# A change to a kernel

A Trainium2 kernel in Tile for eight cores. Each change is traced through the code before it is run; then its result is given, and at the end why.

## The inputs

From the reference program:

~~~python
kernel_name = 'mk_seq_postln_d1_jaxref_r8_83b021'
~~~

The reference program's inputs, by name, type and shape, before any split over the cores:

~~~text
L0_attn_embeddings: bfloat16 [8, 512, 128]
L0_attn_W_Q: bfloat16 [128, 128]
L0_attn_W_K: bfloat16 [128, 128]
L0_attn_W_V: bfloat16 [128, 128]
L0_ffn_gate_w: bfloat16 [128, 8]
L0_ffn_gate_b: bfloat16 [8]
L0_ffn_w1: bfloat16 [8, 128, 512]
L0_ffn_b1: bfloat16 [8, 512]
L0_ffn_w2: bfloat16 [8, 512, 128]
L0_ffn_b2: bfloat16 [8, 128]
L0_ffn_ln_g: bfloat16 [128]
L0_ffn_ln_b: bfloat16 [128]
~~~

## The kernel

This version passes the check below.

~~~python
import concourse.bass as bass
import concourse.tile as tile
from concourse import mybir
from concourse.libnrt import (
    PhysicalAddress,
    get_dma_mask_from_physical,
    logical_to_physical_core_id,
)
F32 = mybir.dt.float32
BF16 = mybir.dt.bfloat16
ALU = mybir.AluOpType
ACT = mybir.ActivationFunctionType
AX = mybir.AxisListType
ET = mybir.EngineType
NEG = -1.0e30
EPS = 1e-5
TEMP = 0.9
def input_shard_spec():
    return {"L0_attn_embeddings": (("core_a", "core_b", "hbm"), None, None)}
def _bcast(ap, parts):
    a = ap.unsqueeze(0)
    return a.broadcast_to([parts, *a.shape[1:]])
def kernel(tc, ins, outs):
    nc = tc.nc
    V, S, T, G = nc.vector, nc.scalar, nc.tensor, nc.gpsimd
    emb = ins["L0_attn_embeddings"]
    out = outs[0]
    scale = 1.0 / float(128.0) ** 0.5
    with (
        tc.sbuf_pool(name="const", bufs=1) as cp,
        tc.sbuf_pool(name="work", bufs=4) as wk,
        tc.sbuf_pool(name="hid", bufs=6) as hp,
        tc.psum_pool(name="ps", bufs=1) as ps,
    ):
        uid = [0]
        def bank(n):
            uid[0] += 1
            return ps.tile([128, 512], F32, name=f"b{uid[0]}", offset=2048 * n)
        def bankh(n):
            uid[0] += 1
            return ps.tile([128, 1024], BF16, name=f"b{uid[0]}", offset=2048 * n)
        def big(n):
            uid[0] += 1
            return ps.tile([128, 2, 512], F32, name=f"b{uid[0]}", offset=4096 * n)
        x_sb = cp.tile([128, 4, 128], BF16, name="x_sb")
        wq = cp.tile([128, 128], BF16, name="wq")
        wk_ = cp.tile([128, 128], BF16, name="wk")
        wva = cp.tile([128, 144], BF16, name="wva")
        gw = cp.tile([128, 8], BF16, name="gw")
        gb = cp.tile([128, 8], BF16, name="gb")
        w1 = cp.tile([128, 8, 512], BF16, name="w1")
        w1p = cp.tile([128, 8, 512], BF16, name="w1p")
        w2 = cp.tile([128, 8, 4, 128], BF16, name="w2")
        b2 = cp.tile([128, 2, 128], BF16, name="b2")
        lng = cp.tile([128, 128], BF16, name="lng")
        lnb = cp.tile([128, 128], BF16, name="lnb")
        w1d = ins["L0_ffn_w1"]
        w2d = ins["L0_ffn_w2"]
        def load_w1(es):
            nc.sync.dma_start(out=w1[:, es], in_=w1d[es].rearrange("e d f -> d e f"))
        def load_w2(es):
            nc.sync.dma_start(out=w2[:, es], in_=w2d[es].rearrange("e (p q) d -> p e q d", q=4))
        V.memset(b2[:], 0.0)
        x_pr = cp.tile([128, 2, 2, 128], BF16, name="x_pr")
        nc.sync.dma_start(out=x_pr[:], in_=emb[0].rearrange("(a p c) d -> p a c d", a=2, c=2))
        nc.sync.dma_start(out=wq[:], in_=ins["L0_attn_W_Q"][:, :])
        nc.sync.dma_start(out=wk_[:], in_=ins["L0_attn_W_K"][:, :])
        nc.sync.dma_start(out=wva[:, 0:128], in_=ins["L0_attn_W_V"][:, :])
        nc.sync.dma_start(out=gw[:], in_=ins["L0_ffn_gate_w"][:, :])
        nc.sync.dma_start(out=x_sb[:], in_=emb[0].rearrange("(c p) d -> p c d", p=128))
        load_w1(slice(0, 1))
        row = cp.tile([128, 8, 512], BF16, name="row")
        def load_row(es):
            nc.sync.dma_start(out=row[:, es], in_=_bcast(w1d[es, 127, :], 128))
        load_row(slice(0, 3))
        for es in (slice(1, 3), slice(3, 6)):
            if es.start > 1:
                load_row(es)
            load_w1(es)
            if es.start == 1:
                nc.sync.dma_start(out=gb[:], in_=_bcast(ins["L0_ffn_gate_b"][:], 128))
        load_w1(slice(6, 8))
        nc.sync.dma_start(out=w1p[127:128].rearrange("o e f -> o (e f)"),
                          in_=ins["L0_ffn_b1"][:, :].rearrange("e f -> (e f)").unsqueeze(0))
        load_w2(slice(0, 2))
        load_row(slice(6, 8))
        load_w2(slice(2, 4))
        load_w2(slice(4, 8))
        for k in range(2):
            nc.sync.dma_start(out=b2[8 * k:8 * k + 8, k], in_=ins["L0_ffn_b2"][:, :])
        nc.sync.dma_start(out=lnb[:], in_=_bcast(ins["L0_ffn_ln_b"][:], 128))
        nc.sync.dma_start(out=lng[:], in_=_bcast(ins["L0_ffn_ln_g"][:], 128))
        gath = [cp.tile([128, 7, 128], BF16, name=f"gath{c}") for c in range(4)]
        groups = [list(range(8))]
        with (
            tc.collective(replica_groups=groups, shared_outs=[g[:] for g in gath], sems=4) as cc,
            tc.manual_schedule(engines={ET.PE, ET.Activation, ET.DVE, ET.Pool}),
        ):
            recv = cc.sems
            negones = cp.tile([128, 128], BF16, name="negones")
            V.memset(negones[:], -1.0)
            ident = cp.tile([128, 128], BF16, name="ident")
            V.memset(ident[:], 0.0)
            dummy = cp.tile([128, 1], F32, name="dummy")
            V.memset(dummy[:], 0.0)
            S.activation(dummy[:], dummy[:], ACT.Exp)
            G.affine_select(out=ident[:], in_=ident[:], compare_op=ALU.not_equal, fill=1.0,
                            base=0, pattern=[[-1, 128]], channel_multiplier=1)
            wide = negones[:].unsqueeze(1).broadcast_to([128, 2, 128])
            wt = bank(7)
            def warm(k, wt=wt):
                for _ in range(k):
                    T.matmul(wt[:, 0:256].rearrange("p (a b) -> p a b", b=128), negones[:], wide)
            warm(8)
            maskq = cp.tile([128, 128], BF16, name="maskq")
            V.memset(maskq[:], 0.0)
            G.affine_select(out=maskq[:], in_=maskq[:], compare_op=ALU.is_ge, fill=NEG,
                            base=0, pattern=[[-1, 128]], channel_multiplier=1)
            epst = cp.tile([128, 1], F32, name="epst")
            V.memset(epst[:], EPS)
            pbs = cp.tile([128, 2, 128], BF16, name="pbs")
            V.memset(pbs[:], 0.0)
            ones = cp.tile([128, 128], BF16, name="ones")
            V.memset(ones[:], 1.0)
            mhalf = cp.tile([128, 1], F32, name="mhalf")
            V.memset(mhalf[:], -0.5)
            va = cp.tile([128, 4, 137], BF16, name="va")
            V.memset(va[:, :, 136:137], 1.0)
            x1b = cp.tile([128, 4, 128], BF16, name="x1b")
            V.memset(x1b[:, :, 127:128], 1.0)
            tieb = cp.tile([128, 8], F32, name="tieb")
            for e in range(8):
                V.memset(tieb[:, e:e + 1], -1e-6 * e)
            xt = cp.tile([128, 512], BF16, name="xt")
            qt = cp.tile([128, 512], BF16, name="qt")
            kt = cp.tile([128, 512], BF16, name="kt")
            for a in range(2):
                xt_ps = bankh(a)
                hs = slice(a * 256, a * 256 + 256)
                for b in range(2):
                    T.transpose(xt_ps[:, b * 128:(b + 1) * 128], x_pr[:, a, b, :], ident[:])
                (S.copy if a == 0 else V.tensor_copy)(
                    xt[:, hs].rearrange("d (p c) -> d p c", c=2), xt_ps[:, 0:256].rearrange("d (c p) -> d p c", c=2))
            warm(2)
            for a in range(2):
                hs = slice(a * 256, a * 256 + 256)
                q_ps = bank(2 + 2 * a)
                T.matmul(q_ps[:, 0:256], wq[:], xt[:, hs])
                S.activation(qt[:, hs], q_ps[:, 0:256], ACT.Copy, scale=scale)
                k_ps = bank(3 + 2 * a)
                T.matmul(k_ps[:, 0:256], wk_[:], xt[:, hs])
                V.tensor_copy(kt[:, hs], k_ps[:, 0:256])
            xe = cp.tile([128, 4, 136], F32, name="xe")
            G.tensor_copy(xe[:, :, 0:128], x_sb[:])
            sp = [None] * 4
            nm = [wk.tile([128, 1], F32, name="nm") for _ in range(4)]
            pq = [wk.tile([128, 512], BF16, name="pq") for _ in range(4)]
            pt = [wk.tile([128, 512], BF16, name="pt") for _ in range(4)]
            def s_mm(i, n):
                k = (i + 1) * 128
                sp[i] = bank(n)[:, 0:k]
                T.matmul(sp[i], qt[:, i * 128:(i + 1) * 128], kt[:, 0:k], start=True, stop=False)
                T.matmul(sp[i][:, k - 128:k], ident[:], maskq[:], start=False, stop=True)
                V.tensor_reduce(nm[i][:], sp[i], AX.X, ALU.max, negate=True)
            def exps(i):
                S.activation(pq[i][:, 0:(i + 1) * 128], sp[i], ACT.Exp, bias=nm[i][:])
            def p_t(i, n):
                tp = bankh(n)
                for j in range(i + 1):
                    js = slice(j * 128, (j + 1) * 128)
                    T.transpose(tp[:, js], pq[i][:, js], ident[:])
                return lambda: V.tensor_copy(pt[i][:, 0:(i + 1) * 128], tp[:, 0:(i + 1) * 128])
            w1q = w1p[:].rearrange("d e (p q) -> d e q p", q=4)
            wvt_ps = bankh(6)
            T.transpose(wvt_ps[:, 0:128], wva[:, 0:128], ident[:])
            wvt = cp.tile([128, 128], BF16, name="wvt")
            S.copy(wvt[:], wvt_ps[:, 0:128])
            G.tensor_copy(wva[:, 136:144], gw[:])
            s_mm(0, 0)
            exps(0)
            s_mm(1, 1)
            sm_ps = bank(6)
            T.matmul(sm_ps[:, 0:8], wvt[:], gw[:])
            T.matmul(sm_ps[:, 8:16], ones[:], gw[:])
            S.copy(wva[:, 128:136], sm_ps[:, 0:8])
            csgb = cp.tile([128, 16], F32, name="csgb")
            S.copy(csgb[:, 0:8], sm_ps[:, 8:16])
            def sub(e, eng=G):
                eng.tensor_tensor(w1p[0:127, e, :], w1[0:127, e, :], row[0:127, e, :], ALU.subtract)
            sub(0)
            exps(1)
            s_mm(2, 2)
            def vproj(a):
                v_ps = bank(6 + a)
                for b in range(2):
                    c = 2 * a + b
                    T.matmul(v_ps[:, b * 144:b * 144 + 144], xt[:, c * 128:(c + 1) * 128], wva[:])
                v3 = v_ps[:, 0:288].rearrange("p (b n) -> p b n", b=2)
                S.copy(va[:, 2 * a:2 * a + 2, 0:136], v3[:, :, 0:136])
                S.copy(xe[:, 2 * a:2 * a + 2, 128:136], v3[:, :, 136:144])
            vproj(0)
            cp0 = p_t(0, 4)
            cp0()
            s_mm(3, 3)
            exps(2)
            vproj(1)
            y = cp.tile([128, 4, 136], F32, name="y")
            mv = cp.tile([128, 4, 2], F32, name="mv")
            rstd = cp.tile([128, 4], F32, name="rstd")
            x1T = cp.tile([128, 4, 128], BF16, name="x1T")
            logit = cp.tile([128, 4, 8], F32, name="logit")
            m8 = cp.tile([128, 4, 8], F32, name="m8")
            p = cp.tile([128, 4, 8], F32, name="p")
            acc = cp.tile([128, 4, 128], F32, name="acc")
            xb = cp.tile([128, 4, 128], F32, name="xb")
            op = [None] * 4
            def pv(i, n):
                op[i] = bank(n)
                for j in range(i + 1):
                    T.matmul(op[i][:, 0:137], pt[i][:, j * 128:(j + 1) * 128], va[:, j, :],
                             start=(j == 0), stop=(j == i))
            def ln1(i):
                V.scalar_tensor_tensor(y[:, i, :], xe[:, i, :], op[i][:, 136:137], op[i][:, 0:136],
                                       ALU.mult, ALU.add)
                er2 = wk.tile([128, 1], F32, name="er2")
                V.tensor_scalar(er2[:], op[i][:, 136:137], EPS, op[i][:, 136:137], ALU.mult, ALU.mult)
                yield
                bs = wk.tile([128, 6], F32, name="bs")
                V.bn_stats(bs[:], y[:, i, 0:128])
                yield
                V.bn_aggr(mv[:, i, :], bs[:])
                yield
                ve = wk.tile([128, 1], F32, name="ve")
                V.tensor_scalar(ve[:], mv[:, i, 1:2], er2[:], None, ALU.add)
                G.tensor_tensor(rstd[:, i:i + 1], ve[:], mhalf[:], ALU.pow)
                yield
                V.tensor_scalar(x1b[:, i, 0:127], y[:, i, 0:127], mv[:, i, 0:1], rstd[:, i:i + 1],
                                ALU.subtract, ALU.mult)
                yield
            x1tp = {}
            def x1t_copy(i, copy):
                copy(x1T[:, i, :], x1tp[i][:, 0:128])
            def x1t_mm(i, n, copy):
                x1tp[i] = tp = bankh(n)
                T.transpose(tp[:, 0:128], x1b[:, i, :], ident[:])
                if copy is not None:
                    x1t_copy(i, copy)
            def gate(a, n0, n1):
                t2 = slice(2 * a, 2 * a + 2)
                sh = [128, 2, 8]
                cs = csgb[:, 0:8].unsqueeze(1).broadcast_to(sh)
                gbb = csgb[:, 8:16].unsqueeze(1).broadcast_to(sh)
                lg = logit[:, t2, :]
                V.tensor_tensor(lg, cs, mv[:, t2, 0:1].broadcast_to(sh), ALU.mult)
                yield
                V.tensor_tensor(lg, y[:, t2, 128:136], lg, ALU.subtract)
                yield
                V.tensor_tensor(lg, lg, rstd[:, t2].unsqueeze(2).broadcast_to(sh), ALU.mult)
                yield
                V.tensor_tensor(lg, lg, gbb, ALU.add)
                yield
                for i in (2 * a, 2 * a + 1):
                    V.max(m8[:, i, :], logit[:, i, :])
                yield
                nb = wk.tile([128, 2], F32, name="nb")
                V.tensor_tensor(nb[:], m8[:, t2, 0], m8[:, t2, 1], ALU.add)
                kp = wk.tile(sh, F32, name="kp")
                V.tensor_tensor(kp[:], lg, m8[:, t2, 1:2].broadcast_to(sh), ALU.is_ge)
                yield
                z = wk.tile(sh, F32, name="z")
                V.scalar_tensor_tensor(z[:], lg, 2.0, nb[:].unsqueeze(2).broadcast_to(sh), ALU.mult, ALU.subtract)
                if a:
                    yield
                th = wk.tile(sh, F32, name="th")
                S.activation(th[:], z[:], ACT.Tanh, scale=0.5 / TEMP)
                yield
                V.tensor_scalar(th[:], th[:], 0.5, 0.5, ALU.mult, ALU.add)
                yield
                V.tensor_tensor(p[:, t2, :], kp[:], th[:], ALU.mult)
                pb = pbs[:, a, :]
                V.tensor_tensor(pb[:, 0:16].rearrange("p (a e) -> p a e", a=2), kp[:], th[:], ALU.mult)
                yield
                tp = bankh(n0)
                T.transpose(tp[:, 0:128], pb, ident[:])
                pT = wk.tile([128, 128], BF16, name="pT")
                (V.tensor_copy if a == 0 else S.copy)(pT[:], tp[:, 0:128])
                yield
                bp = bank(n1)
                T.matmul(bp[:, 0:256], pT[:], b2[:].rearrange("k a d -> k (a d)"))
                bpv = bp[:, 0:256].rearrange("p (a d) -> p a d", a=2)
                if a == 0:
                    V.tensor_tensor(acc[:, t2, :], bpv, acc[:, t2, :], ALU.add)
                else:
                    S.copy(acc[:, t2, :], bpv)
                yield
            def resid(i):
                G.tensor_scalar(xb[:, i, :], y[:, i, 0:128], mv[:, i, 0:1], rstd[:, i:i + 1], ALU.subtract, ALU.mult)
                G.tensor_tensor(xb[:, i, :], xb[:, i, :], lnb[:], ALU.add)
            w1q = w1p[:].rearrange("d e (p q) -> d e q p", q=4)
            hps, hsb = {}, {}
            def ffn1(i, a, n):
                for b in range(2):
                    h_ps = bank(2 * n + b)
                    for f in range(4):
                        T.matmul(h_ps[:, f * 128:(f + 1) * 128], w1q[:, 2 * a + b, f, :], x1T[:, i, :])
                    h = hp.tile([128, 512], BF16, name="h")
                    S.activation(h[:], h_ps[:], ACT.Gelu)
                    hsb[i, a, b] = h
            yb = {}
            def ffn2(i, a, n, n2=None):
                y_ps = bank(n)
                yb[i, a] = ys = [y_ps[:, 0:128], y_ps[:, 128:256] if n2 is None else bank(n2)[:, 0:128]]
                for b in range(2):
                    e = 2 * a + b
                    h = hsb[i, a, b]
                    for f in range(4):
                        T.matmul(ys[b], h[:, f * 128:(f + 1) * 128], w2[:, e, f, :],
                                 start=(f == 0), stop=(f == 3))
            acc2 = cp.tile([128, 128], F32, name="acc2")
            def combine(i, a, g=None):
                for b in range(2):
                    e = 2 * a + b
                    dst = acc2[:] if i == 3 and b else acc[:, i, :]
                    if (e == 0 and i < 2) or (e == 1 and i == 3):
                        V.tensor_scalar(dst, yb[i, a][b], p[:, i, e:e + 1], None, ALU.mult)
                    else:
                        V.scalar_tensor_tensor(dst, yb[i, a][b], p[:, i, e:e + 1], dst, ALU.mult, ALU.add)
                    if b == 0 and g is not None:
                        go(g)
            def moments(src):
                bs = wk.tile([128, 6], F32, name="bs")
                V.bn_stats(bs[:], src)
                yield
                mv2 = wk.tile([128, 2], F32, name="mv2")
                V.bn_aggr(mv2[:], bs[:])
                yield
                return mv2
            def rsqrt(mv2):
                ve = wk.tile([128, 1], F32, name="ve")
                G.tensor_scalar(ve[:], mv2[:, 1:2], EPS, None, ALU.add)
                rs2 = wk.tile([128, 1], F32, name="rs2")
                G.tensor_tensor(rs2[:], ve[:], mhalf[:], ALU.pow)
                return rs2
            def finish(i):
                t = wk.tile([128, 128], F32, name="t")
                u = wk.tile([128, 128], F32, name="u")
                res = wk.tile([128, 128], BF16, name="res")
                if i < 3:
                    mv2 = yield from moments(acc[:, i, :])
                    rs2 = rsqrt(mv2)
                    V.scalar_tensor_tensor(u[:], acc[:, i, :], mv2[:, 0:1], lng[:], ALU.subtract, ALU.mult)
                    yield
                    V.scalar_tensor_tensor(t[:], u[:], rs2[:], xb[:, i, :], ALU.mult, ALU.add)
                    yield
                    mv3 = yield from moments(t[:])
                    rs3 = rsqrt(mv3)
                    yield
                    (V if i == 0 else G).tensor_scalar(res[:], t[:], mv3[:, 0:1], rs3[:], ALU.subtract, ALU.mult)
                else:
                    mv2 = yield from moments(acc[:, i, :])
                    sg = wk.tile([128, 1], F32, name="sg")
                    S.activation(sg[:], mv2[:, 1:2], ACT.Sqrt, bias=epst[:])
                    V.scalar_tensor_tensor(u[:], acc[:, i, :], mv2[:, 0:1], lng[:], ALU.subtract, ALU.mult)
                    e2 = wk.tile([128, 1], F32, name="e2")
                    V.tensor_scalar(e2[:], mv2[:, 1:2], EPS, EPS, ALU.add, ALU.mult)
                    V.scalar_tensor_tensor(t[:], xb[:, i, :], sg[:], u[:], ALU.mult, ALU.add)
                    mv3 = yield from moments(t[:])
                    sg3 = wk.tile([128, 1], F32, name="sg3")
                    S.activation(sg3[:], mv3[:, 1:2], ACT.Sqrt, bias=e2[:])
                    rs3 = wk.tile([128, 1], F32, name="rs3")
                    V.reciprocal(rs3[:], sg3[:])
                    V.tensor_scalar(res[:], t[:], mv3[:, 0:1], rs3[:], ALU.subtract, ALU.mult)
                ts = slice(i * 128, (i + 1) * 128)
                for arm in tc.SwitchCoreId([ET.Pool, ET.SP], n=256):
                    rank = arm.logical % 8
                    base = arm.logical - rank
                    if rank:
                        dst = logical_to_physical_core_id(base, arm.node_id_4)
                        pa = PhysicalAddress.from_phys(dst, node_id=arm.node_id_4)
                        cc.remote_dma(
                            gath[i][:, rank - 1], res[:], remote_sem=recv[i], pid=pa.pnc, routing_id=pa.rid,
                            dma_engine_mask=get_dma_mask_from_physical(arm.pa.phys, dst),
                        )
                    else:
                        cc.wait_entry_barrier(synchronizes=[gath[i][:]])
                        nc.sync.dma_start(out=out[0, ts], in_=res[:])
                        inc = sum(
                            get_dma_mask_from_physical(
                                logical_to_physical_core_id(base + k, arm.node_id_4), arm.pa.phys
                            ).bit_count()
                            for k in range(1, 8)
                        )
                        cc.wait_inc(recv[i], inc, acquire=[gath[i][:]])
                        nc.sync.dma_start(out=out[1:8, ts].rearrange("r p d -> p r d"), in_=gath[i][:])
                yield
            def run(*gens):
                live = list(gens)
                while live:
                    for g in list(live):
                        if next(g, g) is g:
                            live.remove(g)
            def some(queue, k):
                while queue and k:
                    if next(queue[0], queue) is queue:
                        queue.pop(0)
                    else:
                        k -= 1
            L = [ln1(i) for i in range(4)]
            def go(g, k=1):
                for _ in range(k):
                    next(g, None)
            exps(3)
            S.activation(dummy[:], dummy[:], ACT.Gelu)
            pv(0, 6)
            cp1 = p_t(1, 5)
            go(L[0], 2)
            cp1()
            cp2 = p_t(2, 4)
            pv(1, 7)
            cp3 = p_t(3, 5)
            go(L[0], 2)
            sub(1, V)
            go(L[1], 2)
            go(L[0])
            warm(4, bank(1))
            x1t_mm(0, 2, None)
            warm(4, bank(1))
            go(L[1], 2)
            x1t_copy(0, V.tensor_copy)
            ffn1(0, 0, 0)
            G.tensor_tensor(csgb[:, 8:16], gb[:], tieb[:], ALU.add)
            cp2()
            go(L[1])
            pv(2, 6)
            x1t_mm(1, 3, V.tensor_copy)
            ffn1(1, 0, 1)
            cp3()
            pv(3, 7)
            sub(2, V)
            for e in range(3, 6):
                sub(e)
            g0, g1 = gate(0, 4, 4), gate(1, 4, 4)
            go(g0)
            go(L[2])
            go(g0)
            go(L[2])
            go(g0)
            go(L[3])
            go(g0, 2)
            go(L[2])
            go(g0)
            go(L[3])
            ffn1(0, 1, 0)
            go(L[2])
            go(g0)
            go(L[3], 2)
            go(g1, 2)
            sub(6)
            sub(7)
            ffn2(0, 0, 5)
            go(g0, 2)
            combine(0, 0, g1)
            ffn1(1, 1, 1)
            ffn2(1, 0, 6)
            go(L[2])
            combine(1, 0, g1)
            ffn1(0, 2, 0)
            ffn2(0, 1, 7)
            go(g0)
            combine(0, 1, L[3])
            go(g1)
            ffn1(1, 2, 1)
            ffn2(1, 1, 5)
            x1t_mm(2, 4, V.tensor_copy)
            combine(1, 1, g1)
            go(g1)
            ffn1(0, 3, 0)
            go(g1)
            ffn2(0, 2, 6)
            go(g0)
            combine(0, 2, g1)
            ffn1(1, 3, 1)
            ffn2(1, 2, 7)
            x1t_mm(3, 4, V.tensor_copy)
            combine(1, 2, g1)
            for i in range(4):
                resid(i)
            F = [finish(i) for i in range(4)]
            ffn1(2, 0, 0)
            ffn2(0, 3, 5)
            go(g1)
            combine(0, 3)
            ffn1(2, 1, 1)
            ffn2(1, 3, 6)
            go(g1)
            go(F[0])
            combine(1, 3, F[0])
            ffn1(2, 2, 0)
            ffn2(2, 0, 7)
            go(F[0])
            go(F[1])
            combine(2, 0, F[1])
            ffn1(2, 3, 1)
            ffn2(2, 1, 5)
            go(F[0])
            go(F[1])
            combine(2, 1, F[0])
            ffn1(3, 0, 0)
            ffn2(2, 2, 6)
            go(F[0])
            go(F[1])
            combine(2, 2, F[1])
            go(F[0])
            ffn1(3, 1, 1)
            ffn2(2, 3, 7)
            go(F[1], 2)
            combine(2, 3, F[0])
            ffn1(3, 2, 0)
            ffn2(3, 0, 5)
            go(F[2])
            combine(3, 0, F[2])
            go(F[2])
            ffn1(3, 3, 1)
            S.activation(dummy[:], dummy[:], ACT.Sqrt)
            ffn2(3, 1, 6)
            go(F[1])
            combine(3, 1)
            ffn2(3, 2, 7)
            combine(3, 2, F[2])
            ffn2(3, 3, 5, 4)
            combine(3, 3, F[2])
            V.tensor_tensor(acc[:, 3, :], acc[:, 3, :], acc2[:], ALU.add)
            go(F[3])
            go(F[2], 2)
            go(F[3], 2)
            go(F[2], 9)
            go(F[3], 20)
~~~

## The check

Each version is built for the chip and then run in the instruction-level simulator with its race detector on. The run must end, and the outputs must be finite and agree with the reference within bounds. A version can fail by a data race, a semaphore race, a deadlock, NaN or inf, wrong values, a read of memory that it has not written, or a refusal by the build. The simulator fills memory that was never written with NaN and refuses most reads of bytes that still belong to an earlier tile. Tile gives a tile its slot at its first write; tiles of one tag take their slots in the order in which the code first writes them, while other ready work may be reordered; a deadlock over slots is found when the kernel is built. The race detector takes semaphore waits and drains, with what follows from them, as order. Queue order serves between TensorE's matmuls and transposes, except in the row-tile case below; on another engine it does not order a compute instruction's write after an earlier compute instruction's read, whatever the distance. It also counts as data races, when nothing orders them, two engines on one PSUM bank and 32-partition quadrant, reads included; two matmuls from different row tiles of one tiling mode into one bank and quadrant; and two Pool instructions in which different Q7 cores both read or both write the same 16 partitions, the cores being counted from each operand's start partition. A wait on an engine's compute instruction covers its earlier compute instructions. Most reads of SBUF or PSUM bytes last written under another tensor's name are refused, padding included.

## Change 1, to the kernel above

~~~diff
--- before.py
+++ after.py
@@ -72,13 +72,12 @@
         row = cp.tile([128, 8, 512], BF16, name="row")
         def load_row(es):
             nc.sync.dma_start(out=row[:, es], in_=_bcast(w1d[es, 127, :], 128))
+        nc.sync.dma_start(out=gb[:], in_=_bcast(ins["L0_ffn_gate_b"][:], 128))
         load_row(slice(0, 3))
         for es in (slice(1, 3), slice(3, 6)):
             if es.start > 1:
                 load_row(es)
             load_w1(es)
-            if es.start == 1:
-                nc.sync.dma_start(out=gb[:], in_=_bcast(ins["L0_ffn_gate_b"][:], 128))
         load_w1(slice(6, 8))
         nc.sync.dma_start(out=w1p[127:128].rearrange("o e f -> o (e f)"),
                           in_=ins["L0_ffn_b1"][:, :].rearrange("e f -> (e f)").unsqueeze(0))
@@ -187,6 +186,7 @@
             S.copy(csgb[:, 0:8], sm_ps[:, 8:16])
             def sub(e, eng=G):
                 eng.tensor_tensor(w1p[0:127, e, :], w1[0:127, e, :], row[0:127, e, :], ALU.subtract)
+            G.tensor_tensor(csgb[:, 8:16], gb[:], tieb[:], ALU.add)
             sub(0)
             exps(1)
             s_mm(2, 2)
@@ -298,8 +298,8 @@
                 G.tensor_tensor(xb[:, i, :], xb[:, i, :], lnb[:], ALU.add)
             w1q = w1p[:].rearrange("d e (p q) -> d e q p", q=4)
             hps, hsb = {}, {}
-            def ffn1(i, a, n):
-                for b in range(2):
+            def ffn1(i, a, n, bs=(0, 1)):
+                for b in bs:
                     h_ps = bank(2 * n + b)
                     for f in range(4):
                         T.matmul(h_ps[:, f * 128:(f + 1) * 128], w1q[:, 2 * a + b, f, :], x1T[:, i, :])
@@ -424,46 +424,51 @@
             go(L[0])
             warm(4, bank(1))
             x1t_mm(0, 2, None)
-            warm(4, bank(1))
-            go(L[1], 2)
+            warm(3, bank(1))
+            go(L[1])
+            sub(2)
+            go(L[1])
             x1t_copy(0, V.tensor_copy)
-            ffn1(0, 0, 0)
-            G.tensor_tensor(csgb[:, 8:16], gb[:], tieb[:], ALU.add)
+            ffn1(0, 0, 0, (0,))
+            g0, g1 = gate(0, 4, 4), gate(1, 4, 4)
+            go(g0)
             cp2()
+            go(g0)
             go(L[1])
+            x1t_mm(1, 3, None)
+            ffn1(0, 0, 0, (1,))
             pv(2, 6)
-            x1t_mm(1, 3, V.tensor_copy)
+            go(g0)
+            x1t_copy(1, V.tensor_copy)
             ffn1(1, 0, 1)
-            cp3()
-            pv(3, 7)
-            sub(2, V)
             for e in range(3, 6):
                 sub(e)
-            g0, g1 = gate(0, 4, 4), gate(1, 4, 4)
+            go(g0)
+            cp3()
             go(g0)
             go(L[2])
-            go(g0)
-            go(L[2])
-            go(g0)
-            go(L[3])
             go(g0, 2)
-            go(L[2])
-            go(g0)
-            go(L[3])
+            pv(3, 7)
             ffn1(0, 1, 0)
             go(L[2])
-            go(g0)
-            go(L[3], 2)
-            go(g1, 2)
-            sub(6)
-            sub(7)
+            go(L[3])
+            go(L[2])
+            go(L[3])
+            go(L[2])
+            go(L[3])
+            go(g0)
+            go(L[3])
             ffn2(0, 0, 5)
-            go(g0, 2)
+            go(g1)
+            go(g0)
+            go(g1)
             combine(0, 0, g1)
             ffn1(1, 1, 1)
             ffn2(1, 0, 6)
             go(L[2])
             combine(1, 0, g1)
+            sub(6)
+            sub(7, V)
             ffn1(0, 2, 0)
             ffn2(0, 1, 7)
             go(g0)
~~~

### Trace

1. The diff, hunk by hunk.
 - Hunk 1: the `gb` DMA moves ahead of `load_row(slice(0, 3))`. It touches `gb` [128,8] and the sync queue.
 - Hunk 2: the Pool add into `csgb[:, 8:16]` moves ahead of `sub(0)`. It reads `gb` and `tieb`.
 - Hunk 3: `ffn1` gains `bs=(0, 1)`, selecting which half runs. It touches banks 2n and 2n+1 and the `h` tag.
 - Hunk 4: calls are reordered. One warm matmul goes, `sub(2)` moves to Pool and `sub(7)` to Vector, the copy for `x1t_mm(1, 3, ...)` is split off, and the `g0`, `g1`, `L` steps, `cp3` and `pv(3,7)` shift.

2. `gb` and `csgb`. Does the earlier add read anything unwritten? The `gb` DMA is issued before the collective block, and `V.memset(tieb[:, e:e + 1], -1e-6 * e)` covers all 8 columns before the projections. The output is columns 8:16, while `S.copy(csgb[:, 0:8], ...)` writes columns 0:8, so the ranges are disjoint. `csgb` is allocated just above the add. All operands are SBUF, so Pool may take them. The first reader of `csgb[:, 8:16]` is step 4 of `gate`, which comes later. The DMA waits on no compute, so Pool cannot be caught in a cycle through it. Closed.

3. `ffn1` with `bs`. `bs` is a parameter local to `ffn1`; the `bs` tiles in `ln1` and `moments` are locals there. `ffn1(0, 0, 0, (0,))` writes bank 0 and `hsb[0,0,0]`; `ffn1(0, 0, 0, (1,))` writes bank 1 and `hsb[0,0,1]`. Both precede `ffn2(0, 0, 5)`. Bank 1 was last held by the `warm` tiles, which nobody reads, and bank 0 by `sp[0]`, read by `nm` and `exps(0)` earlier. First writes of `h` run in the order (0,0,0), (0,0,1), (1,0,0), (1,0,1), (0,1,0), (0,1,1): six tiles in six slots. The seventh comes with `ffn1(1, 1, 1)`, emitted after `ffn2(0, 0, 5)` read the first two. No slot cycle.

4. The `ln1` steps. They are 1 `y`/`er2`, 2 `bn_stats`, 3 `bn_aggr`, 4 `ve` and the pow, 5 `x1b`.
 - L[0] has all five before `x1t_mm(0, 2, None)`.
 - L[1] has 1 and 2, then `go(L[1])` = 3, `sub(2)`, `go(L[1])` = 4, and 5 just before `x1t_mm(1, 3, None)`. So the transpose reads a written `x1b[:, 1]`.
 - L[2] takes 1 after `pv(2, 6)`, then 2, 3, 4 around L[3], and 5 before `combine(1, 0, g1)`.
 - L[3] takes 1 after `pv(3, 7)`, then 2, 3, 4, and 5 inside `combine(0, 1, L[3])`.
 The old code had also spent four steps of each by that point, so every later `go` lands on the same step. `bs`, `ve` and `er2` each get four tiles in four slots here.

5. The `gate` steps for `g0`. The first `go(g0)` needs `mv[:, 0:2]`: L[1] step 3 is emitted earlier. The second reads `y` columns 128:136 for tiles 0 and 1, written in steps 1. The third needs `rstd[:, 0:2]`: L[1]'s Pool pow is earlier. The fourth needs `csgb[:, 8:16]`, closed above. The fifth is `V.max`; `go(g0, 2)` gives 6 and 7 (`kp`, `z`, tanh), then 8 alone, then 9, which writes `p`. `combine(0, 0, g1)`, reading `p[:, 0, 0:1]`, follows. Nine steps are spent, as with 1+1+1+2+1+1+2 before, so step 10 is still the `go(g0)` after `ffn2(0, 1, 7)`.

6. The steps for `g1`. Step 1 needs `mv` of tiles 2 and 3: L[3] step 3 precedes it. Step 2 needs `y` for both, done. Step 3 sits inside `combine(0, 0, g1)` and needs `rstd[:, 2:4]`: the order `go(L[3])` (3), `go(g0)`, `go(L[3])` (4), `ffn2(0, 0, 5)` puts L[3]'s pow earlier. Step 4 is in `combine(1, 0, g1)`. The count is three after the first `combine`, as before.

7. PSUM banks. Could a pinned tile be overwritten before its last reader, or wait on a reader queued behind its successor?
 - Bank 2: `x1tp[0]` is copied by `x1t_copy(0, ...)` long before `ffn1(1, 0, 1)`.
 - Bank 3: `x1tp[1]` is now copied after `pv(2, 6)` and the third `g0` step, still before `ffn1(1, 0, 1)` takes bank 3; the transpose's earlier neighbours on TensorE use banks 0, 1 and 6.
 - Bank 4: `cp2()` drains it before the gate's transpose.
 - Bank 5: `p_t(3, 5)` is drained by `cp3()`, now later, but before `ffn2(0, 0, 5)`.
 - Bank 6: `op[0]` is read by L[0] step 1 before `pv(2, 6)`; `op[2]` by L[2] step 1 before `ffn2(1, 0, 6)`.
 - Bank 7: `op[1]` is read before `pv(3, 7)`; `op[3]` by L[3] step 1 before `ffn2(0, 1, 7)`.
 Each successor's first write is emitted after its predecessor's last access, so program-ordered queues form no cycle. Each bank passes between engines through a producer and consumer, which Tile joins with semaphores; the Trainium skill's PSUM page warns that two engines on one bank and quadrant collide even for reads, and no moved line adds such a concurrent reader.

8. Attention inputs. `pv(2, 6)` needs `pt[2]`: `cp2()` is emitted two `go`s earlier. `pv(3, 7)` needs `pt[3]`: `cp3()` is earlier. `ffn1(1, 0, 1)` needs `x1T[:, 1]`: `x1t_copy(1, ...)` is directly before it.

9. The `sub` calls. `ffn1(0, 1, 0)` reads experts 2 and 3: `sub(2)` and the loop 3 to 5 are earlier. Experts 4 and 5 are read first in `ffn1(0, 2, 0)`. `sub(6)` and `sub(7, V)` now follow `combine(1, 0, g1)`; experts 6 and 7 are read first by `ffn1(0, 3, 0)`, after them. Are the engines legal? `tensor_tensor` subtract on bf16 SBUF, partitions 0:127, start 0 for every operand on both; no quadrants differ. Pool's cores split partitions alike on every call. Row 127 is written only by the bias DMA, disjoint. On Pool, `sub(2)` stands before L[1]'s pow and waits for `w1` experts 1 and 2 and `row` experts 0 to 2, which are free-running DMAs: delay only.

10. Warm-up and `acc`. One fewer matmul in a bank nobody reads changes no value. The bias step `V.tensor_tensor(acc[:, t2, :], bpv, acc[:, t2, :], ALU.add)` is still the later `go(g0)`, after both `combine(0, 0)` and `combine(1, 0)` wrote `acc`. The remote section is untouched.

11. Weighing. No read precedes its write, every generator count matches, and banks and `h` slots follow in order. The riskiest new access is `g1` step 3 reading `rstd[:, 2:4]`, closed by the fourth `go(L[3])` ahead of `ffn2(0, 0, 5)`. The forecast is a pass.

Verdict before the run: it passes the check (chance of passing: 95 in 100).

### Result

The version passed the check.

## Why change 1 passed

A near version read memory that it had not written, or went out of bounds:

~~~text
concourse.bass_interp.WorkerFailure: Worker process crashed during simulation: 1 (exit code 1), 2 (exit code 1), 3 (exit code 1), 4 (exit code 1), 5 (exit code 1), 6 (exit code 1), 7 (exit code 1), 8 (exit code 1)
Worker 1 raised RuntimeError: Attempt to read data for sbuf tensor acc_288 (id: 60) accessed memory that's uninitialized
(The other workers' errors are in this exception's `raised`, and on stderr.)
~~~

From that version to this one:

~~~diff
--- before.py
+++ after.py
@@ -460,4 +460,5 @@
             go(L[3])
             ffn2(0, 0, 5)
+            go(g1)
             go(g0)
             go(g1)
~~~

The place that could most easily break is the number of `go(g1)` steps. `gate(1, 4, 4)` has twelve steps: the extra `if a: yield` adds one to `gate(0, 4, 4)`'s eleven, and the twelfth does `S.copy(acc[:, t2, :], bpv)`, the first write of `acc` for tiles 2 and 3. `combine(2, 0, F[1])` then reads that memory: with `i` = 2 and `e` = 0 its test `(e == 0 and i < 2)` fails, so `V.scalar_tensor_tensor` takes `dst` as an input.

In this version `g1` advances twice after `ffn2(0, 0, 5)` and once in `combine(0, 0, g1)`. Nine further steps follow, the last being the `go(g1)` after `ffn2(1, 3, 6)`, which is step 12, ahead of `combine(2, 0, F[1])`. The old `go(g1, 2)` gave the same count.

The near version lacks one `go(g1)`, so its last step is 11 and the copy is never emitted. Its message, "sbuf tensor acc_288 ... uninitialized", fits; the reading instruction is not named, and the likely one is that first `V.scalar_tensor_tensor`. `p` for these tiles is still written there, at step 10. The deciding rule is the check's refusal of unwritten memory, applied to the code's step count.

The trace in hindsight. The forecast was right. Step 6 decided it: "The count is three after the first `combine`, as before" is correct, and with unchanged later lines it leads to twelve steps. One detail of step 7 is wrong: of the TensorE work near the bank 3 transpose, `ffn1(0, 0, 0, (1,))` on bank 1 and `pv(2, 6)` on bank 6 come after it, and what comes shortly before it uses banks 0, 1 and 2; none of these is bank 3, so the conclusion holds. The other steps are true. The trace did not carry `g1` to step 12: step 10 treats only the `a == 0` bias addition, and step 11 names the `rstd[:, 2:4]` read as riskiest, though the near run shows that a missing step leaves `acc` for tiles 2 and 3 unwritten. The pass settles the doubts about `csgb`, banks and `h` slots in the simulator; nothing here was run on a chip.

To carry over. When a change redistributes the steps of a generator that emits instructions, count its steps to the last one and check that the buffer it first writes is written before its first accumulating read.
